# A change to a kernel

A Trainium2 kernel in Tile. Each change is traced through the code before it is run; then its result is given, and at the end why.

## The inputs

From the reference program:

~~~python
kernel_name = 'mk_decoder_preln_d2_seqx_r4_5f9f77'
~~~

The reference program's inputs, by name, type and shape:

~~~text
x: float32 [8, 112, 512]
ctx_2048: float32 [8, 375, 512]
mask_BxS2_ik0: int32 [8, 375]
mask_BxS2_bk0: bool [8, 375]
L0_attn_wq: float32 [512, 512]
L0_attn_bq: float32 [512]
L0_attn_wk: float32 [512, 512]
L0_attn_bk: float32 [512]
L0_attn_wv: float32 [512, 512]
L0_attn_bv: float32 [512]
L0_attn_wo: float32 [512, 512]
L0_attn_bo: float32 [512]
L0_xattn_Wq: float32 [512, 512]
L0_xattn_bq: float32 [512]
L0_xattn_Wk: float32 [512, 512]
L0_xattn_bk: float32 [512]
L0_xattn_Wv: float32 [512, 512]
L0_xattn_bv: float32 [512]
L0_xattn_Wo: float32 [512, 512]
L0_xattn_bo: float32 [512]
L0_xattn_ln_gamma: float32 [512]
L0_xattn_ln_beta: float32 [512]
L0_xattn_residual_scale: float32 []
L0_ffn_ln1_w: float32 [512]
L0_ffn_ln2_w: float32 [512]
L0_ffn_Wq: float32 [512, 4096]
L0_ffn_Wk: float32 [512, 512]
L0_ffn_Wv: float32 [512, 512]
L0_ffn_Wo: float32 [4096, 512]
L0_ffn_Wr: float32 [512, 32]
L0_ffn_expert_bias: float32 [32]
L0_ffn_Wg: float32 [32, 512, 256]
L0_ffn_Wu: float32 [32, 512, 256]
L0_ffn_Wd: float32 [32, 256, 512]
L0_ffn_Wsg: float32 [512, 256]
L0_ffn_Wsu: float32 [512, 256]
L0_ffn_Wsd: float32 [256, 512]
L1_attn_Wq: float32 [512, 512]
L1_attn_Wk: float32 [512, 512]
L1_attn_Wv: float32 [512, 512]
L1_attn_Wo: float32 [512, 512]
L1_attn_learnable_bias: float32 [32, 256]
L1_attn_softmax_offset: float32 [32]
L1_xattn_norm_w: float32 [512]
L1_xattn_wq: float32 [512, 512]
L1_xattn_wk: float32 [512, 512]
L1_xattn_wv: float32 [512, 512]
L1_xattn_wo: float32 [512, 512]
L1_xattn_wg: float32 [512, 512]
L1_ffn_w_gate: float32 [2048, 512]
L1_ffn_w_up: float32 [2048, 512]
L1_ffn_w_down: float32 [512, 2048]
~~~

## The kernel

This version passes the check below. Parts that the changes do not touch are left out, as marked.

~~~python
from contextlib import ExitStack, contextmanager
import numpy as np
import concourse.bass as bass
import concourse.tile as tile
from concourse import mybir
from concourse._compat import with_exitstack
from concourse.masks import make_causal_mask, make_identity
FP = mybir.dt.float32
BF = mybir.dt.bfloat16
U8 = mybir.dt.uint8
I32 = mybir.dt.int32
AF = mybir.ActivationFunctionType
ALU = mybir.AluOpType
AX = mybir.AxisListType
PSUM = bass.MemoryType.PSUM
P = 128
B, S, D = 8, 112, 512
S2 = 375
NT = B * S
NTT = NT // P
HALF = NT // 2
HB = B // 2
KC = D // P
NKC = 3
KEYS = S2 // NKC
TAIL = 96
EARLY = S2 - TAIL
NEXP, NI, TOPK = 32, 256, 8
NBLK_MIN = NT * TOPK // P
NBLK = (NT * TOPK - NEXP) // P + NEXP
NWB = 4
BLOCKS_AT_ONCE = 4
# ... lines 33 to 38 stand in the diff
    V, A, G = nc.vector, nc.scalar, nc.gpsimd
    const = ctx.enter_context(tc.tile_pool(name="const", bufs=1))
    xp = ctx.enter_context(tc.tile_pool(name="xp", bufs=1))
    wp = ctx.enter_context(tc.tile_pool(name="wp", bufs=6))
    act = ctx.enter_context(tc.tile_pool(name="act", bufs=1))
    sm = ctx.enter_context(tc.tile_pool(name="sm", bufs=3))
    work = [None]
    ps = ctx.enter_context(tc.tile_pool(name="ps", bufs=2, space=PSUM))
    @contextmanager
    def phase(name):
# ... lines 49 to 62 stand in the diff
    def load_w(src, name):
        w = wp.tile([P, 4, 512], FP, tag="w", name=name)
        nc.sync.dma_start(w, src)
        return w
    def load_row(pool, src, name):
        r = pool.tile([P, src.shape[-1]], FP, tag=name, name=name)
        nc.sync.dma_start(r, src.partition_broadcast(P))
        return r
    cols = const.tile([P, 28], FP, tag="cols", name="cols")
    nc.sync.dma_start(cols, a["cols"])
    bq0, bk0, bq1, bk1, ln1w, ln2w, normw = (cols[:, 4 * i : 4 * i + 4] for i in range(7))
    shape_consts = const.tile([P, 4 * S + P + 12], FP, tag="shape_consts", name="shape_consts")
    nc.sync.dma_start(shape_consts, a["shape_consts"])
    cos0, sin0, cos1, sin1 = (shape_consts[:, i * S : (i + 1) * S] for i in range(4))
    rot1 = shape_consts[:, 4 * S : 4 * S + P]
    mask4 = shape_consts[:, 4 * S + P : 4 * S + P + 4]
    mask8 = shape_consts[:, 4 * S + P + 4 : 4 * S + P + 12]
    ident = const.tile([P, P], FP, tag="ident", name="ident")
    make_identity(nc, ident)
    causal = const.tile([S, S], FP, tag="causal", name="causal")
    make_causal_mask(nc, causal, NEG)
    eps5 = const.tile([P, 1], FP, tag="eps5", name="eps5")
    G.memset(eps5, 1e-5)
    eps6 = const.tile([P, 1], FP, tag="eps6", name="eps6")
    G.memset(eps6, 1e-6)
    causal4 = causal.unsqueeze(1).to_broadcast([S, 4, S])
    def rsqrt(dst, src, eps, scale=1.0):
        A.activation(dst, src, AF.Sqrt, bias=eps, scale=scale)
        V.reciprocal(dst, dst)
    def row_stats(mv, src):
        st = sm.tile([P, 6], FP, tag="bn", name="bn")
        V.bn_stats(st, src)
        V.bn_aggr(mv, st)
    def layernorm_scales(src):
        mv = sm.tile([P, NTT, 2], FP, tag="mv", name="mv")
        for t in range(NTT):
            row_stats(mv[:, t, :], src[t])
        rstd = sm.tile([P, NTT], FP, tag="rstd", name="rstd")
        rsqrt(rstd, mv[:, :, 1], eps5)
        return mv, rstd
    def normed(dst, src, mv, rstd, t):
        V.tensor_scalar(dst, src, mv[:, t, 0:1], rstd[:, t : t + 1], ALU.subtract, ALU.mult)
    def transpose_tile(hT, src, t, weight=None):
        tp = tp_ps()
        for c in range(KC):
            nc.tensor.transpose(tp[:, c * P : (c + 1) * P], src[:, c * P : (c + 1) * P], ident)
        dst = hT[:, :, t * P : (t + 1) * P]
        tpv = tp.rearrange("p (c q) -> p c q", c=KC)
        if weight is None:
            A.copy(dst, tpv)
        else:
            V.tensor_tensor(dst, tpv, weight.unsqueeze(2).to_broadcast([P, KC, P]), ALU.mult)
    def layernorm_T(hT):
        mv, rstd = layernorm_scales(x)
        for t in range(NTT):
            xn = work[0].tile([P, D], FP, tag="xn", name="xn")
            normed(xn, x[t], mv, rstd, t)
            transpose_tile(hT, xn, t)
    def rmsnorm_T(hT, src, weight, eps):
        ss = sm.tile([P, NTT], FP, tag="ss", name="ss")
        for t in range(NTT):
            sq = work[0].tile([P, D], FP, tag="xn", name="sq")
            A.activation(sq, src[t], AF.Square, accum_out=ss[:, t : t + 1])
        rstd = sm.tile([P, NTT], FP, tag="rstd", name="rstd")
        rsqrt(rstd, ss, eps, scale=1.0 / D)
        for t in range(NTT):
            xn = work[0].tile([P, D], FP, tag="xn", name="xn")
# ... lines 130 to 133 left out
    def matmul_k(dst, lhs, rhs, n=KC):
        for k in range(n):
            nc.tensor.matmul(dst, lhs(k), rhs(k), start=(k == 0), stop=(k == n - 1))
    def project_T(hT, w, c, half):
        pp = mm_ps()
# ... lines 139 to 144 left out
    def project_T_all(dst, hT, w, bias=None):
# ... lines 146 to 160 left out
    def value_tile(rows, nh, dh, tag, chunks=1):
        va = work[0].tile([P, chunks, nh, dh + 1], FP, tag=tag, name=tag)
        G.memset(va[:rows, :, :, dh : dh + 1], 1.0)
        return va
    def softmax_exp(s, mx):
        V.tensor_tensor(s, s, mx.unsqueeze(2).to_broadcast(list(s.shape)), ALU.subtract)
        A.activation(s, s, AF.Exp)
    def transpose_probs(s, tag):
        tp = tp_ps()
        for j in range(4):
            nc.tensor.transpose(tp[:S, j * S : (j + 1) * S], s[:, j, :], ident[:S, :S])
        pT = work[0].tile([S, 4, S], FP, tag=tag, name=tag, bufs=3)
# ... lines 173 to 176 left out
    def attention_out(oT, b, po, dh, nh, rec):
        on = work[0].tile([S, D], FP, tag="on", name="on")
# ... lines 179 to 184 left out
        tp = tp_ps()
        for c in range(KC):
            nc.tensor.transpose(tp[:, c * S : (c + 1) * S], on[:, c * P : (c + 1) * P], ident[:S, :S])
        A.copy(
            oT[:, :, b * S : (b + 1) * S], tp[:, : KC * S].rearrange("p (c q) -> p c q", c=KC)
# ... lines 190 to 192 left out
    def project_rows(hT, w, t, n=KC):
        pp = mm_ps()
        matmul_k(pp, lambda k: hT[:, k, t * P : (t + 1) * P], lambda k: w[:, k, :], n)
        return pp
    def self_values(hT, w, b, va, nh, dh, bias=None):
        pp = mm_ps()
        matmul_k(pp[:S, :], lambda k: hT[:, k, b * S : (b + 1) * S], lambda k: w[:, k, :])
        src = pp[:S, :].rearrange("p (h e) -> p h e", e=dh)
        if bias is None:
            V.tensor_copy(va[:S, 0, :, :dh], src)
        else:
            V.tensor_tensor(
                va[:S, 0, :, :dh], src, bias[:S, :].rearrange("p (h e) -> p h e", e=dh), ALU.add
            )
    def l0_self_attention():
        wq, wk_, wv, wo = (load_w(a[n], n) for n in ("a0_wq", "a0_wk", "a0_wv", "a0_wo"))
        with phase("a0") as p0:
# ... lines 210 to 213 left out
            for t in range(NTT):
                G.tensor_tensor(x[t], x[t], bo, ALU.add)
            qT = p0.tile([P, KC, NT], FP, tag="qT", name="qT")
            kT = p0.tile([P, KC, NT], FP, tag="kT", name="kT")
            oT = p0.tile([P, KC, NT], FP, tag="oT", name="oT")
            project_T_all(qT, hT, wq, bq0)
            project_T_all(kT, hT, wk_, bk0)
            for b in range(B):
                va = value_tile(S, 16, 32, "va")
                self_values(hT, wv, b, va, 16, 32, bv)
                kbd = work[0].tile([P, KC, 4, S], FP, tag="kbd", name="kbd")
                probs = []
                for c in range(KC):
                    block_diagonal(kbd[:, c], kT[:, c, b * S : (b + 1) * S], mask4, 4)
                    sc = sc_ps()
                    nc.tensor.matmul(
                        sc[:S, : 4 * S], qT[:, c, b * S : (b + 1) * S],
                        kbd[:, c].rearrange("p j q -> p (j q)"), start=True, stop=True,
                    )
                    s = work[0].tile([S, 4, S], FP, tag="s", name="s", bufs=4)
                    V.scalar_tensor_tensor(
                        s, sc[:S, : 4 * S].rearrange("p (j q) -> p j q", j=4),
                        32.0**-0.5, causal4, ALU.mult, ALU.add,
                    )
                    mx = sm.tile([S, 4], FP, tag="mx", name="mx")
                    V.tensor_reduce(mx, s, AX.X, ALU.max)
                    softmax_exp(s, mx)
                    probs.append(s)
                po = o_ps()
                for c in range(KC):
                    pT = transpose_probs(probs[c], "pT")
                    for j in range(4):
                        h = 4 * c + j
                        nc.tensor.matmul(
                            po[:S, h // 8, h % 8 * 33 : h % 8 * 33 + 33], pT[:, j, :],
                            va[:S, 0, h, :], start=True, stop=True,
                        )
                rec = sm.tile([S, 16], FP, tag="rec", name="rec")
                V.reciprocal(rec.rearrange("p (g h) -> p g h", g=2), sums_of(po, 32, 16))
                attention_out(oT, b, po, 32, 16, rec)
            for t in range(NTT):
# ... lines 255 to 261 stand in the diff
            pp = mm_ps()
            matmul_k(pp[:, :S2], lambda k: wk_[:, k, c * P : (c + 1) * P], lambda k: cT[:, k, :])
            if bias is None:
                A.copy(kT[:, c, :], pp[:, :S2])
            else:
                A.activation(kT[:, c, :], pp[:, :S2], AF.Identity, bias=bias[:, c : c + 1])
        return kT, cT
    def context_values(cT, wv, bias):
        va = value_tile(KEYS, 16, 32, "vax", NKC)
        for kc in range(NKC):
            pp = mm_ps()
            matmul_k(
                pp[:KEYS, :], lambda k: cT[:, k, kc * KEYS : (kc + 1) * KEYS], lambda k: wv[:, k, :]
            )
            src = pp[:KEYS, :].rearrange("p (h e) -> p h e", e=32)
            if bias is None:
                V.tensor_copy(va[:KEYS, kc, :, :32], src)
            else:
                V.tensor_tensor(
                    va[:KEYS, kc, :, :32], src,
                    bias[:KEYS, :].rearrange("p (h e) -> p h e", e=32), ALU.add,
                )
        return va
    def context_average(po, c, pT, va):
        for j in range(4):
            h = 4 * c + j
            for kc in range(NKC):
                nc.tensor.matmul(
                    po[:S, h // 8, h % 8 * 33 : h % 8 * 33 + 33], pT[:, kc, j, :],
                    va[:KEYS, kc, h, :], start=(kc == 0), stop=(kc == NKC - 1),
                )
    def any_early():
        with tc.tile_pool(name="early", bufs=1) as tmp:
            return counted_early(tmp)
    def counted_early(tmp):
        mi = tmp.tile([KEYS, B, NKC], I32, tag="em", name="em")
        nc.sync.dma_start(mi.rearrange("p b k -> p (b k)"), a["c0_mask"])
        mf = tmp.tile([KEYS, B, NKC], FP, tag="emf", name="emf")
        V.tensor_copy(mf, mi)
        V.tensor_scalar(mf, mf, 0.5, None, ALU.is_gt)
        G.affine_select(
            out=mf[:, :, NKC - 1], in_=mf[:, :, NKC - 1], compare_op=ALU.is_gt, fill=0.0,
            base=KEYS - TAIL, pattern=[[0, B]], channel_multiplier=-1,
        )
        rows = tmp.tile([KEYS, 1], FP, tag="emr", name="emr")
        V.tensor_reduce(rows, mf.rearrange("p b k -> p (b k)"), AX.X, ALU.add)
        one = tmp.tile([KEYS, 1], FP, tag="emo", name="emo")
        G.memset(one, 1.0)
        pp = sc_ps()
        nc.tensor.matmul(pp[:1, :1], rows, one, start=True, stop=True)
        n0 = const.tile([1, 1], I32, tag="en0", name="en0")
        V.tensor_copy(n0, pp[:1, :1])
        m1 = tmp.tile([1, B, S2], U8, tag="em1", name="em1")
        nc.sync.dma_start(m1.rearrange("p b k -> p (b k)"), a["c1_mask"])
        f1 = tmp.tile([1, B, EARLY], FP, tag="em1f", name="em1f")
        V.tensor_copy(f1, m1[:, :, :EARLY])
        r1 = tmp.tile([1, 1], FP, tag="em1r", name="em1r")
        V.tensor_reduce(r1, f1.rearrange("p b k -> p (b k)"), AX.X, ALU.add)
# ... lines 320 to 322 left out
    def tail_contexts(pool, extra=0):
        cT = pool.tile([P, B, KC, TAIL + extra], FP, tag="cTt", name="cTt")
        for b in range(B):
            nc.sync.dma_start(cT[:, b, :, :TAIL], a["ctxT"][b][:, :, EARLY:])
        return cT
    def tail_keys(kT, cT, wk_, bias):
        for half in range(2):
            bs = slice(half * HB, (half + 1) * HB)
            for c in range(KC):
                pp = mm_ps()
                matmul_k(
                    pp[:, : HB * TAIL], lambda k: wk_[:, k, c * P : (c + 1) * P],
                    lambda k: cT[:, bs, k, :TAIL],
                )
                src = pp[:, : HB * TAIL].rearrange("p (b k) -> p b k", b=HB)
                if bias is None:
                    A.copy(kT[:, c, bs, :], src)
                else:
                    A.activation(kT[:, c, bs, :], src, AF.Identity, bias=bias[:, c : c + 1])
    def tail_average(po, c, pT, va, rows):
        for j in range(4):
            h = 4 * c + j
            nc.tensor.matmul(
                po[:S, h // 8, h % 8 * 33 : h % 8 * 33 + 33], pT[:rows, j, :], va[:rows, h, :],
                start=True, stop=True,
            )
    def l0_cross_attention(early):
        wq, wk_, wv, wo = (load_w(a[n], n) for n in ("c0_wq", "c0_wk", "c0_wv", "c0_wo"))
        with phase("c0") as p0:
            bv = load_row(p0, a["c0_bv"], "bv")
            bo = load_row(p0, a["c0_bo"], "bo")
            gamma = load_row(p0, a["c0_gamma"], "gamma")
            beta = load_row(p0, a["c0_beta"], "beta")
            rs = load_row(p0, a["c0_rs"], "rs")
            V.tensor_scalar(rs, rs, 0.0, 0.3, ALU.max, ALU.min)
            V.tensor_scalar_mul(bo, bo, rs)
            def mask_terms(src, rows, n, name):
                mi = p0.tile([rows, n], I32, tag=f"{name}i", name=f"{name}i")
                with nc.allow_non_contiguous_dma(reason="one word of each key"):
                    nc.sync.dma_start(mi, src)
                mf = p0.tile([rows, n], FP, tag=f"{name}f", name=f"{name}f")
                V.tensor_copy(mf, mi)
                V.tensor_scalar(mf, mf, 0.5, None, ALU.is_gt)
                mbias = p0.tile([rows, n], FP, tag=f"{name}b", name=f"{name}b")
                V.tensor_scalar(mbias, mf, -1.0, 50.0, ALU.add, ALU.mult)
                mscale = p0.tile([rows, n], FP, tag=f"{name}s", name=f"{name}s")
                V.tensor_scalar_mul(mscale, mf, 32.0**-0.5)
                return mbias, mscale
# ... lines 371 to 383 stand in the diff
            def finish(b, po):
                den = sm.tile([S, 16], FP, tag="den", name="den")
                V.tensor_scalar_mul(
                    den.rearrange("p (g h) -> p g h", g=2), sums_of(po, 32, 16), 1.0 + 1e-8
                )
                rec = sm.tile([S, 16], FP, tag="rec", name="rec")
                V.reciprocal(rec, den)
                attention_out(oT, b, po, 32, 16, rec)
            def from_last_keys(stay):
                mbias, mscale = mask_terms(
# ... lines 394 to 423 stand in the diff
                        sc = sc_ps()
                        nc.tensor.matmul(
                            sc[:TAIL, : 4 * S], kT[:, c, b, :],
                            qbd[:, c].rearrange("p j q -> p (j q)"), start=True, stop=True,
                        )
                        pT = work[0].tile([TAIL + 1, 4, S], FP, tag="pTt", name="pTt", bufs=3)
                        e = pT[:TAIL].rearrange("p j q -> p (j q)")
                        V.tensor_scalar(e, sc[:TAIL, : 4 * S], -lim, lim, ALU.max, ALU.min)
                        A.activation(e, e, AF.Exp, bias=mbias[:, b : b + 1],
                                     scale=mscale[:, b : b + 1])
                        A.activation(pT[TAIL:].rearrange("p j q -> p (j q)"), far[TAIL:, :], AF.Exp)
                        if pending is not None:
                            tail_average(po, *pending, va, TAIL + 1)
                        pending = c, pT
                    tail_average(po, *pending, va, TAIL + 1)
                    finish(b, po)
            def from_all_keys():
# ... lines 441 to 447 stand in the diff
                    for c in range(KC):
                        pT = work[0].tile([KEYS, NKC, 4, S], FP, tag="pTx", name="pTx")
                        for kc in range(NKC):
                            i = b * NKC + kc
                            sc = sc_ps()
                            nc.tensor.matmul(
                                sc[:KEYS, : 4 * S], kT[:, c, kc * KEYS : (kc + 1) * KEYS],
                                qbd[:, c].rearrange("p j q -> p (j q)"), start=True, stop=True,
                            )
                            e = pT[:, kc].rearrange("p j q -> p (j q)")
                            V.tensor_scalar(e, sc[:KEYS, : 4 * S], -lim, lim, ALU.max, ALU.min)
                            A.activation(e, e, AF.Exp, bias=mbias[:, i : i + 1],
                                         scale=mscale[:, i : i + 1])
                        if pending is not None:
                            context_average(po, *pending, va)
                        pending = c, pT
                    context_average(po, *pending, va)
                    finish(b, po)
            by_early(early, "c0", from_last_keys, from_all_keys)
            mv = sm.tile([P, NTT, 2], FP, tag="mv", name="mv")
            delta = [p0.tile([P, D], FP, tag=f"d{t}", name=f"d{t}") for t in range(NTT)]
            for t in range(NTT):
                pp = project_rows(oT, wo, t)
                V.scalar_tensor_tensor(delta[t], pp, rs, bo, ALU.mult, ALU.add)
                row_stats(mv[:, t, :], delta[t])
            rstd = sm.tile([P, NTT], FP, tag="rstd", name="rstd")
            rsqrt(rstd, mv[:, :, 1], eps5)
            for t in range(NTT):
                normed(delta[t], delta[t], mv, rstd, t)
                G.tensor_tensor(delta[t], delta[t], gamma, ALU.mult)
                V.tensor_tensor(x[t], x[t], delta[t], ALU.add)
    def by_early(early, name, last_keys, all_keys):
        n = nc.values_load(early[0:1, 0:1], min_val=0, max_val=B * S2)
        outer = work[0]
        with tc.If(n < 1) as no_early:
            with tc.tile_pool(name=f"{name}s", bufs=1) as stay, tc.tile_pool(name=f"{name}t", bufs=2) as w:
                work[0] = w
                last_keys(stay)
        with no_early.Else():
            with tc.tile_pool(name=f"{name}a", bufs=2) as w:
                work[0] = w
                all_keys()
        work[0] = outer
    def l0_block():
        with tc.tile_pool(name="y", bufs=1) as yp:
            y = [yp.tile([P, D], FP, tag=f"y{t}", name=f"y{t}") for t in range(NTT)]
# ... lines 494 to 500 left out
    def rope_halves(dst, pp):
        src = pp.rearrange("p (b q) -> p b q", q=S)
        qc = work[0].tile([P, HB, S], FP, tag="qc", name="qc")
        V.tensor_tensor(qc, src, cos0.unsqueeze(1).to_broadcast([P, HB, S]), ALU.mult)
        qs = work[0].tile([P, HB, S], FP, tag="qs", name="qs")
        for lo, hi in ((0, 64), (64, 0)):
            V.tensor_tensor(
                qs[lo : lo + 64], src[hi : hi + 64],
                sin0[lo : lo + 64].unsqueeze(1).to_broadcast([64, HB, S]), ALU.mult,
            )
        G.tensor_tensor(dst.rearrange("p (b q) -> p b q", q=S), qc, qs, ALU.add)
    def l0_block_attention(y):
        wk_, wv = load_w(a["f0_wk"], "f0_wk"), load_w(a["f0_wv"], "f0_wv")
        with phase("f0") as p0:
            hT = new_hT()
            rmsnorm_T(hT, y, ln1w, eps5)
            kT = p0.tile([P, 4, NT], FP, tag="kT", name="kT")
            v = p0.tile([S, B, D], FP, tag="v", name="v")
            def new_queries(hg):
                qT = p0.tile([P, 4, NT], FP, tag="qT", name="qT", bufs=2)
# ... lines 521 to 527 left out
            qT, wq = new_queries(0)
# ... lines 529 to 534 left out
            def probabilities(hg, qT, b):
                sc = sc_ps()
                tok = slice(b * S, (b + 1) * S)
                for j in range(4):
                    nc.tensor.matmul(
                        sc[:S, j * S : (j + 1) * S], qT[:, j, tok], kT[:, hg // 2, tok],
                        start=True, stop=True,
                    )
                s = work[0].tile([S, 4, S], FP, tag="s", name="s", bufs=4)
                V.scalar_tensor_tensor(
                    s, sc[:S, : 4 * S].rearrange("p (j q) -> p j q", j=4),
                    128.0**-0.5, causal4, ALU.mult, ALU.add,
                )
                mx = sm.tile([S, 4], FP, tag="mx", name="mx")
                V.tensor_reduce(mx, s, AX.X, ALU.max)
                softmax_exp(s, mx)
                den = sm.tile([S, 4], FP, tag="den", name="den")
                V.tensor_reduce(den, s, AX.X, ALU.add)
                rec = sm.tile([S, 4], FP, tag="rec", name="rec")
                V.reciprocal(rec, den)
                G.tensor_tensor(s, s, rec.unsqueeze(2).to_broadcast([S, 4, S]), ALU.mult)
                return s
            outs = o_ps()
            def average(hg, oT, b, s):
                pT = transpose_probs(s, "pT")
                po = outs[:, b % 2, :]
                kv = hg // 2
                nc.tensor.matmul(
                    po[:, : 4 * S], v[:, b, kv * P : (kv + 1) * P],
                    pT.rearrange("p j q -> p (j q)"), start=True, stop=True,
                )
                A.copy(
                    oT[:, :, b * S : (b + 1) * S], po[:, : 4 * S].rearrange("p (j q) -> p j q", j=4)
                )
            def project_out(oT, wo, t):
                V.tensor_tensor(y[t], y[t], project_rows(oT, wo, t), ALU.add)
            waiting, finished = [], []
            for hg in range(8):
                wo = load_w(a["f0_wo"][hg], "f0_wo")
                oT = p0.tile([P, 4, NT], FP, tag="oT", name="oT", bufs=2)
                if hg < 7:
                    qT_next, wq = new_queries(hg + 1)
                for b in range(B):
                    waiting.append((hg, oT, b, probabilities(hg, qT, b)))
                    if hg < 7:
                        project_queries(qT_next, wq, b)
                    if len(waiting) > 2:
                        average(*waiting.pop(0))
# ... lines 583 to 586 left out
                qT = qT_next
            for one in waiting:
# ... lines 589 to 603 left out
    def l0_block_experts(y):
        with phase("e0") as p0:
# ... lines 606 to 629 left out
            before = p0.tile([P, P], BF, tag="before", name="before")
# ... lines 631 to 661 left out
            den = p0.tile([P, NTT], FP, tag="wden", name="wden")
# ... lines 663 to 666 left out
            earlier = p0.tile([P, NTT + 1, NEXP], BF, tag="earlier", name="earlier")
# ... lines 668 to 680 left out
            more = sm.tile([NEXP, NTT], FP, tag="more", name="more")
# ... lines 682 to 705 left out
            same = p0.tile([P, NBLK - NWB], FP, tag="same", name="same")
# ... lines 707 to 749 left out
            tok = p0.tile([P, NBLK], FP, tag="tok", name="tok")
# ... lines 751 to 769 left out
            rows = [p0.tile([P, D + NEXP], FP, tag=f"hrow{i}", name=f"hrow{i}") for i in range(NWB)]
# ... lines 771 to 781 left out
            def hidden(i):
                h = rows[i % NWB]
                wgu, wd = wbuf[i % NWB]
                tp = tp_ps()
# ... lines 786 to 804 left out
            def back(i, hid, w):
                wd = wbuf[i % NWB][1]
                tp = sc_ps()
# ... lines 808 to 844 left out
    def gated(dst, wg, wu, hT):
        for half in range(2):
            tok = slice(half * HALF, (half + 1) * HALF)
# ... lines 848 to 853 left out
    def l1_self_attention():
        wq, wk_, wv, wo = (load_w(a[n], n) for n in ("a1_wq", "a1_wk", "a1_wv", "a1_wo"))
        with phase("a1") as p0:
            rows = p0.tile([S, 32, S], FP, tag="rows", name="rows")
# ... lines 858 to 881 left out
            qT = p0.tile([P, KC, NT], FP, tag="qT", name="qT")
            kT = p0.tile([P, KC, NT], FP, tag="kT", name="kT")
            oT = p0.tile([P, KC, NT], FP, tag="oT", name="oT")
            def rope16(dst, pp):
# ... lines 886 to 890 left out
                V.tensor_tensor(
                    qs, pr[:, :HALF].rearrange("p (b q) -> p b q", q=S),
                    sin1.unsqueeze(1).to_broadcast([P, HB, S]), ALU.mult,
                )
                qc = work[0].tile([P, HB, S], FP, tag="qc", name="qc")
                G.tensor_tensor(
                    qc, raw.rearrange("p (b q) -> p b q", q=S),
                    cos1.unsqueeze(1).to_broadcast([P, HB, S]), ALU.mult,
                )
                V.tensor_tensor(dst.rearrange("p (b q) -> p b q", q=S), qc, qs, ALU.add)
            for dst, w in ((qT, wq), (kT, wk_)):
                for half in range(2):
                    for c in range(KC):
                        rope16(dst[:, c, half * HALF : (half + 1) * HALF], project_T(hT, w, c, half))
            for b in range(B):
                tok = slice(b * S, (b + 1) * S)
                va = value_tile(S, 32, 16, "va")
                self_values(hT, wv, b, va, 32, 16)
                mxs = sm.tile([S, 32], FP, tag="mxs", name="mxs")
                po = o_ps()
                def probabilities(c, g, kbd):
                    h0 = 8 * c + 4 * g
                    sc = sc_ps()
                    nc.tensor.matmul(
                        sc[:S, : 4 * S], qT[:, c, tok],
                        kbd[:, 4 * g : 4 * g + 4, :].rearrange("p j q -> p (j q)"),
                        start=True, stop=True,
                    )
                    s = work[0].tile([S, 4, S], FP, tag="s", name="s", bufs=4)
                    V.scalar_tensor_tensor(
                        s, sc[:S, : 4 * S].rearrange("p (j q) -> p j q", j=4),
                        16.0**-0.5, dist[:, h0 : h0 + 4, :], ALU.mult, ALU.add,
                    )
                    mx = mxs[:, h0 : h0 + 4]
                    V.tensor_reduce(mx, s, AX.X, ALU.max)
                    V.tensor_tensor(mx, mx, off[:, h0 : h0 + 4], ALU.max)
                    softmax_exp(s, mx)
                    return h0, s
                def average(h0, s):
                    pT = transpose_probs(s, "pT")
                    for j in range(4):
                        h = h0 + j
                        nc.tensor.matmul(
                            po[:S, h // 16, h % 16 * 17 : h % 16 * 17 + 17], pT[:, j, :],
                            va[:S, 0, h, :], start=True, stop=True,
                        )
                waiting = []
                for c in range(KC):
                    kbd = work[0].tile([P, 8, S], FP, tag="kbd", name="kbd8")
                    block_diagonal(kbd, kT[:, c, tok], mask8, 8)
                    for g in range(2):
                        waiting.append(probabilities(c, g, kbd))
                        if len(waiting) > 2:
                            average(*waiting.pop(0))
                for one in waiting:
                    average(*one)
                den = sm.tile([S, 32], FP, tag="den", name="den")
                V.tensor_tensor(den, off, mxs, ALU.subtract)
                A.activation(den, den, AF.Exp)
                rec = sm.tile([S, 32], FP, tag="rec", name="rec")
                dv = den.rearrange("p (g h) -> p g h", g=2)
                V.tensor_tensor(dv, dv, sums_of(po, 16, 32), ALU.add)
                V.reciprocal(rec, den)
                attention_out(oT, b, po, 16, 32, rec)
            for t in range(NTT):
                V.tensor_tensor(x[t], x[t], project_rows(oT, wo, t), ALU.add)
    def l1_cross_attention(early):
# ... lines 958 to 963 stand in the diff
            )
            hT = new_hT()
            mv, rstd = layernorm_scales(x)
            for t in range(NTT):
                normed(xn[t], x[t], mv, rstd, t)
            rmsnorm_T(hT, xn, normw, eps6)
            gate = xn
            for t in range(NTT):
                A.activation(gate[t], project_rows(hT, wg, t), AF.Sigmoid)
            qT = p0.tile([P, KC, NT], FP, tag="qT", name="qT")
# ... lines 974 to 980 stand in the diff
                V.tensor_scalar(mbias, mbias, -1.0, -NEG, ALU.add, ALU.mult)
                return mbias, some
            def finish(b, po, some):
                rec = sm.tile([S, 16], FP, tag="rec", name="rec")
                V.reciprocal(rec.rearrange("p (g h) -> p g h", g=2), sums_of(po, 32, 16))
# ... lines 986 to 1040 stand in the diff
                    kT, cT = context_keys(b, wk_, None)
                    va = context_values(cT, wv, None)
                    mbias, some = mask_of(b, 0, "mbias")
                    po = o_ps()
                    def probabilities(c):
                        s = work[0].tile([S, 4, S2], FP, tag="sx", name="sx")
                        for j in range(4):
                            rows = slice(32 * j, 32 * j + 32)
                            sc = sc_ps()
                            nc.tensor.matmul(
                                sc[:S, :S2], qT[rows, c, tok], kT[rows, c, :], start=True, stop=True
                            )
                            V.scalar_tensor_tensor(
                                s[:, j, :], sc[:S, :S2], 32.0**-0.5, mbias, ALU.mult, ALU.add
                            )
                        mx = sm.tile([S, 4], FP, tag="mx", name="mx")
                        V.tensor_reduce(mx, s, AX.X, ALU.max)
                        softmax_exp(s, mx)
                        return c, s
                    def average(c, s):
                        pT = work[0].tile([KEYS, NKC, 4, S], FP, tag="pTx", name="pTx")
                        for kc in range(NKC):
                            tp = tp_ps()
                            for j in range(4):
                                nc.tensor.transpose(
                                    tp[:KEYS, j * S : (j + 1) * S],
                                    s[:, j, kc * KEYS : (kc + 1) * KEYS], ident[:S, :S],
                                )
                            A.copy(pT[:, kc], tp[:KEYS, : 4 * S].rearrange("p (j q) -> p j q", j=4))
                        context_average(po, c, pT, va)
                    pending = None
                    for c in range(KC):
                        now = probabilities(c)
                        if pending is not None:
                            average(*pending)
                        pending = now
                    average(*pending)
                    finish(b, po, some)
            by_early(early, "c1", from_last_keys, from_all_keys)
            for t in range(NTT):
                V.tensor_tensor(gate[t], gate[t], project_rows(oT, wo, t), ALU.mult)
                G.tensor_tensor(x[t], x[t], gate[t], ALU.add)
    def l1_feed_forward():
        with phase("f1") as p0:
# ... lines 1085 to 1087 left out
            for i in range(4):
                wg, wu = load_w(a["f1_wg"][i], "f1_wg"), load_w(a["f1_wu"][i], "f1_wu")
                for c in range(4):
                    cs = slice(c * P, (c + 1) * P)
                    gated(h[:, 4 * i + c, :], wg[:, :, cs], wu[:, :, cs], hT)
            wd = [load_w(a["f1_wd"][i], "f1_wd") for i in range(4)]
            for t in range(NTT):
                po = tp_ps()
# ... lines 1096 to 1192 left out
~~~

## The check

Each version is built for the chip and then run in the instruction-level simulator with its race detector on. The run must end, and the outputs must be finite and agree with the reference within bounds. A version can fail by a data race, a semaphore race, a deadlock, NaN or inf, wrong values, a read of memory that it has not written, or a refusal by the build. The simulator fills memory that was never written with NaN and refuses most reads of bytes that still belong to an earlier tile. Tile gives a tile its slot at its first write; tiles of one tag take their slots in the order in which the code first writes them, while other ready work may be reordered; a deadlock over slots is found when the kernel is built.

## Change 1, to the kernel above

~~~diff
--- before.py
+++ after.py
@@ -33,6 +33,7 @@
 NEG = -1.0e30
 STRUCK = -3.0e38
 LAG = 5
+HEADS = (0, 2, 1, 3)
 @with_exitstack
 def decoder(ctx: ExitStack, tc: tile.TileContext, a, out: bass.AP):
     nc = tc.nc
@@ -49,14 +50,33 @@
         with tc.tile_pool(name=name, bufs=1) as stay, tc.tile_pool(name=f"{name}w", bufs=2) as w:
             work[0] = w
             yield stay
+    pair = [ps.tile([P, 2, 512], FP, tag=f"pair{i}", name=f"pair{i}", bufs=1) for i in range(4)]
+    turns = {"mm": 0, "sc": 0, "tp": 0, "four": 0}
+    def turn(what):
+        turns[what] += 1
+        return turns[what] % 2
     def mm_ps():
-        return ps.tile([P, 512], FP, tag="mm", name="mm")
+        return pair[0][:, turn("mm"), :]
     def sc_ps():
-        return ps.tile([P, 512], FP, tag="sc", name="sc")
+        return pair[1][:, turn("sc"), :]
     def tp_ps():
-        return ps.tile([P, 512], FP, tag="tp", name="tp")
+        return pair[2][:, turn("tp"), :]
     def o_ps():
-        return ps.tile([P, 2, 512], FP, tag="o", name="o", bufs=1)
+        return pair[3]
+    def one_mm_ps():
+        return pair[0][:, 0, :]
+    def sums_ps():
+        return pair[0][:, 1, :]
+    def four_ps():
+        return pair[1 + 2 * turn("four")]
+    def four_heads(dst, lhs, rhs, n):
+        for j in range(4):
+            rows = slice(32 * j, 32 * j + 32)
+            nc.tensor.matmul(
+                dst[: lhs.shape[-1], j % 2, j // 2 * n : (j // 2 + 1) * n], lhs[rows], rhs[rows],
+                start=True, stop=True,
+            )
+        return dst[: lhs.shape[-1], :, : 2 * n]
     x = [xp.tile([P, D], FP, tag=f"x{t}", name=f"x{t}") for t in range(NTT)]
     for t in range(NTT):
         nc.sync.dma_start(x[t], a["x"][t * P : (t + 1) * P, :])
@@ -255,7 +275,7 @@
                 pp = project_rows(oT, wo, t)
                 V.tensor_tensor(x[t], x[t], pp, ALU.add)
     def context_keys(b, wk_, bias):
-        cT = work[0].tile([P, KC, S2], FP, tag="cT", name="cT")
+        cT = work[0].tile([P, KC, S2], FP, tag="cT", name="cT", bufs=1)
         nc.sync.dma_start(cT, a["ctxT"][b])
         kT = work[0].tile([P, KC, S2], FP, tag="kTx", name="kTx")
         for c in range(KC):
@@ -371,13 +391,19 @@
             lim = 50.0 * 32.0**0.5
             hT = new_hT()
             layernorm_T(hT)
+            cTt = tail_contexts(p0, 1)
+            for b in range(B):
+                ce = work[0].tile([P, KC, EARLY], FP, tag="cTe", name="cTe", bufs=1)
+                nc.sync.dma_start(ce, a["ctxT"][b][:, :, :EARLY])
+                V.tensor_reduce(cTt[:, b, :, TAIL : TAIL + 1].rearrange("p c o -> p (c o)"), ce,
+                                AX.X, ALU.add)
             for t in range(NTT):
                 G.tensor_tensor(x[t], x[t], beta, ALU.add)
             qT = p0.tile([P, KC, NT], FP, tag="qT", name="qT")
             oT = p0.tile([P, KC, NT], FP, tag="oT", name="oT")
             project_T_all(qT, hT, wq, bq1)
-            def queries_by_head(b):
-                qbd = work[0].tile([P, KC, 4, S], FP, tag="kbd", name="qbd")
+            def queries_by_head(b, bufs):
+                qbd = work[0].tile([P, KC, 4, S], FP, tag="kbd", name="qbd", bufs=bufs)
                 for c in range(KC):
                     block_diagonal(qbd[:, c], qT[:, c, b * S : (b + 1) * S], mask4, 4)
                 return qbd
@@ -394,30 +420,24 @@
                     a["c0_mask"].rearrange("p (b k) -> p b k", k=NKC)[KEYS - TAIL :, :, NKC - 1],
                     TAIL, B, "mt",
                 )
-                cT = tail_contexts(stay, 1)
-                for b in range(B):
-                    ce = work[0].tile([P, KC, EARLY], FP, tag="cTe", name="cTe")
-                    nc.sync.dma_start(ce, a["ctxT"][b][:, :, :EARLY])
-                    V.tensor_reduce(cT[:, b, :, TAIL : TAIL + 1].rearrange("p c o -> p (c o)"), ce,
-                                    AX.X, ALU.add)
                 bvs = stay.tile([TAIL + 1, D], FP, tag="bvs", name="bvs")
                 V.tensor_copy(bvs, bv[: TAIL + 1, :])
                 V.tensor_scalar_mul(bvs[TAIL:, :], bvs[TAIL:, :], float(EARLY))
                 far = stay.tile([TAIL + 1, 4 * S], FP, tag="far", name="far")
                 G.memset(far[TAIL:, :], -50.0)
                 kT = stay.tile([P, KC, B, TAIL], FP, tag="kTt", name="kTt")
-                tail_keys(kT, cT, wk_, bk1)
+                tail_keys(kT, cTt, wk_, bk1)
                 for b in range(B):
                     va = work[0].tile([TAIL + 1, 16, 33], FP, tag="vat", name="vat")
                     G.memset(va[:TAIL, :, 32:33], 1.0)
                     G.memset(va[TAIL:, :, 32:33], float(EARLY))
                     pp = mm_ps()
-                    matmul_k(pp[: TAIL + 1, :], lambda k: cT[:, b, k, :], lambda k: wv[:, k, :])
+                    matmul_k(pp[: TAIL + 1, :], lambda k: cTt[:, b, k, :], lambda k: wv[:, k, :])
                     V.tensor_tensor(
                         va[:, :, :32], pp[: TAIL + 1, :].rearrange("p (h e) -> p h e", e=32),
                         bvs.rearrange("p (h e) -> p h e", e=32), ALU.add,
                     )
-                    qbd = queries_by_head(b)
+                    qbd = queries_by_head(b, 2)
                     po = o_ps()
                     pending = None
                     for c in range(KC):
@@ -441,7 +461,7 @@
                 mbias, mscale = mask_terms(a["c0_mask"], KEYS, B * NKC, "ma")
                 for b in range(B):
                     kT, cT = context_keys(b, wk_, bk1)
-                    qbd = queries_by_head(b)
+                    qbd = queries_by_head(b, 1)
                     va = context_values(cT, wv, bv)
                     po = o_ps()
                     pending = None
@@ -958,6 +978,7 @@
         wg, wq, wk_, wv, wo = (load_w(a[n], n) for n in ("c1_wg", "c1_wq", "c1_wk", "c1_wv", "c1_wo"))
         with phase("c1") as p0:
             xn = [p0.tile([P, D], FP, tag=f"g{t}", name=f"xn{t}") for t in range(NTT)]
+            cTt = tail_contexts(p0)
             mask = p0.tile([S, B, S2], U8, tag="mask", name="mask")
             nc.sync.dma_start(
                 mask.rearrange("p b k -> p (b k)"), a["c1_mask"].partition_broadcast(S)
@@ -974,7 +995,7 @@
             oT = p0.tile([P, KC, NT], FP, tag="oT", name="oT")
             project_T_all(qT, hT, wq)
             def mask_of(b, lo, tag):
-                mbias = work[0].tile([S, S2 - lo], FP, tag=tag, name=tag)
+                mbias = work[0].tile([S, S2 - lo], FP, tag=tag, name=tag, bufs=2 if lo else 1)
                 V.tensor_copy(mbias, mask[:, b, lo:])
                 some = sm.tile([S, 1], FP, tag="some", name="some")
                 V.tensor_reduce(some, mbias, AX.X, ALU.max)
@@ -986,55 +1007,63 @@
                 V.tensor_scalar_mul(rec, rec, some)
                 attention_out(oT, b, po, 32, 16, rec)
             def from_last_keys(stay):
-                cT = tail_contexts(stay)
                 kT = stay.tile([P, KC, B, TAIL], FP, tag="kTt", name="kTt")
-                tail_keys(kT, cT, wk_, None)
+                tail_keys(kT, cTt, wk_, None)
+                pv = sums_ps()
+                def probabilities(b, c, va, mbias, some):
+                    sc = four_heads(four_ps(), qT[:, c, b * S : (b + 1) * S], kT[:, c, b, :], TAIL)
+                    s = work[0].tile([S, 4, TAIL], FP, tag="st", name="st", bufs=5)
+                    V.scalar_tensor_tensor(
+                        s.rearrange("p (i g) k -> p i (g k)", i=2), sc, 32.0**-0.5,
+                        mbias.unsqueeze(1).to_broadcast([S, 2, 2 * TAIL]), ALU.mult, ALU.add,
+                    )
+                    mx = sm.tile([S, 4], FP, tag="mx", name="mx")
+                    V.tensor_reduce(mx, s, AX.X, ALU.max)
+                    softmax_exp(s, mx)
+                    den = sm.tile([S, 4], FP, tag="den4", name="den4")
+                    V.tensor_reduce(den, s, AX.X, ALU.add)
+                    rec = sm.tile([S, 4], FP, tag="rec4", name="rec4")
+                    V.reciprocal(rec, den)
+                    V.tensor_scalar_mul(rec, rec, some)
+                    G.tensor_tensor(s, s, rec.unsqueeze(2).to_broadcast([S, 4, TAIL]), ALU.mult)
+                    return b, c, va, s
+                def average(b, c, va, s):
+                    tp = tp_ps()
+                    for j in range(4):
+                        nc.tensor.transpose(
+                            tp[:TAIL, j * S : (j + 1) * S], s[:, j, :], ident[:S, :S]
+                        )
+                    pT = work[0].tile([TAIL, 4, S], FP, tag="pTt", name="pTt", bufs=3)
+                    A.copy(pT, tp[:TAIL, : 4 * S].rearrange("p (j q) -> p j q", j=4))
+                    for i, j in enumerate(HEADS):
+                        h = 4 * c + j
+                        nc.tensor.matmul(
+                            pv[32 * j : 32 * j + 32, c * S : (c + 1) * S],
+                            va[:, 32 * h : 32 * h + 32], pT[:, i, :], start=True, stop=True,
+                        )
+                    if c % 2:
+                        A.copy(
+                            oT[:, c - 1 : c + 1, b * S : (b + 1) * S],
+                            pv[:, (c - 1) * S : (c + 1) * S].rearrange("p (c q) -> p c q", c=2),
+                        )
+                waiting = []
                 for b in range(B):
-                    tok = slice(b * S, (b + 1) * S)
-                    va = work[0].tile([TAIL, 16, 33], FP, tag="vat", name="vat")
-                    G.memset(va[:, :, 32:33], 1.0)
-                    pp = mm_ps()
-                    matmul_k(pp[:TAIL, :], lambda k: cT[:, b, k, :], lambda k: wv[:, k, :])
-                    A.copy(va[:, :, :32], pp[:TAIL, :].rearrange("p (h e) -> p h e", e=32))
-                    mbias, some = mask_of(b, EARLY, "mbt")
-                    po = o_ps()
-                    def probabilities(c):
-                        kbd = work[0].tile([P, 4, TAIL], FP, tag="kbt", name="kbt")
-                        G.tensor_tensor(
-                            kbd, kT[:, c, b, :].unsqueeze(1).to_broadcast([P, 4, TAIL]),
-                            mask4.unsqueeze(2).to_broadcast([P, 4, TAIL]), ALU.mult,
-                        )
-                        sc = sc_ps()
-                        nc.tensor.matmul(
-                            sc[:S, : 4 * TAIL], qT[:, c, tok], kbd.rearrange("p j k -> p (j k)"),
-                            start=True, stop=True,
-                        )
-                        s = work[0].tile([S, 4, TAIL], FP, tag="st", name="st", bufs=4)
-                        V.scalar_tensor_tensor(
-                            s, sc[:S, : 4 * TAIL].rearrange("p (j k) -> p j k", j=4), 32.0**-0.5,
-                            mbias.unsqueeze(1).to_broadcast([S, 4, TAIL]), ALU.mult, ALU.add,
-                        )
-                        mx = sm.tile([S, 4], FP, tag="mx", name="mx")
-                        V.tensor_reduce(mx, s, AX.X, ALU.max)
-                        softmax_exp(s, mx)
-                        return c, s
-                    def average(c, s):
-                        tp = tp_ps()
-                        for j in range(4):
-                            nc.tensor.transpose(
-                                tp[:TAIL, j * S : (j + 1) * S], s[:, j, :], ident[:S, :S]
-                            )
-                        pT = work[0].tile([TAIL, 4, S], FP, tag="pTt", name="pTt", bufs=3)
-                        A.copy(pT, tp[:TAIL, : 4 * S].rearrange("p (j q) -> p j q", j=4))
-                        tail_average(po, c, pT, va, TAIL)
-                    waiting = []
+                    va = work[0].tile([TAIL, D], FP, tag="vat", name="vat", bufs=3)
+                    pp = one_mm_ps()
+                    matmul_k(pp[:TAIL, :], lambda k: cTt[:, b, k, :], lambda k: wv[:, k, :])
+                    A.copy(va, pp[:TAIL, :])
+                    mbt, some = mask_of(b, EARLY, "mbt")
+                    mbias = work[0].tile([S, 2 * TAIL], FP, tag="mbt2", name="mbt2")
+                    V.tensor_copy(
+                        mbias.rearrange("p (g k) -> p g k", g=2),
+                        mbt.unsqueeze(1).to_broadcast([S, 2, TAIL]),
+                    )
                     for c in range(KC):
-                        waiting.append(probabilities(c))
-                        if len(waiting) > 2:
+                        waiting.append(probabilities(b, c, va, mbias, some))
+                        if len(waiting) > 3:
                             average(*waiting.pop(0))
-                    for one in waiting:
-                        average(*one)
-                    finish(b, po, some)
+                for one in waiting:
+                    average(*one)
             def from_all_keys():
                 for b in range(B):
                     tok = slice(b * S, (b + 1) * S)
~~~

### Trace

1. Hunks in order.
- `HEADS = (0, 2, 1, 3)`: a head order.
- PSUM: tags mm, sc, tp, o become `pair0`..`pair3`, each [P, 2, 512] with bufs=1. `turn` picks the bank. `one_mm_ps`, `sums_ps`, `four_ps` and `four_heads` are new.
- `context_keys`: `cT` gets bufs=1.
- c0: `cTt` and the `cTe` sums move before the If; `queries_by_head` takes bufs (2 or 1); `from_last_keys` reads `cTt`.
- c1: `cTt` moves into `p0`; `mask_of` takes bufs 2 or 1.
- c1 `from_last_keys`: no `kbd`, four K=32 score matmuls, sums applied to `s` on GpSimd, values written straight into `pv` at partitions 32j, and `waiting` crosses batches.

2. Do the banks fit? Each pair is 2 * 512 * 4 = 4096 bytes, or two banks; four pairs make eight banks. Before, mm 2, sc 2, tp 2 and o 2 also made eight. Every `[:, k, :]` slice is exactly one bank.

3. Can a rotating view overwrite a live one? The first `mm_ps()` gives bank 1, the second bank 0, the third bank 1. The third's writes follow in code the reads of the first. Dependencies through the shared tile order a TensorE write against the Vector or Scalar read of the same bank. Python traces both branches of the If, and each branch uses fixed slices, so no runtime count is involved.

4. Is `cTt` complete before `tail_keys` in c0? `tail_contexts(p0, 1)` loads columns 0..95 for each b, and `V.tensor_reduce(cTt[:, b, :, TAIL : TAIL + 1]...)` writes column 96 for all eight b. The value matmul reads `cTt[:, b, k, :]`, all 97 columns. Everything is written. In c1, extra=0 and all 96 columns come from the DMA.

5. Space in the c0 Else branch. Added: `cTt` 8*4*97*4 = 12416 and `cTe` 4*279*4 = 4464. Removed: one `cT` of 6000 and one `kbd` of 7168. Net growth is 3712 bytes.
Visible tiles: const about 3584, x 14336, wp 49152, hT presumably 14336, sm about 2500, bias rows 8224, qT and oT 28672, delta 14336, masks 512, `cTt` 12416, xn 4096, cTe 4480.
The branch pool holds cT 6000, kTx 12000, kbd 7168, vax 12672, pTx 10752 and on 4096, together 52688. The sum is near 209330, against about 208 KiB. Some tiles, hT's pool among them, are left out. The sum leans towards fitting but is not exact.

6. c1 Else branch: `cTt` adds 12288, and one `cT` and one `mbias` go. The p0 tiles are about 58300 and the branch pool about 59000; with the shared 84000 and xn 4096 this stays near 205400. It has more room than c0.

7. Do the single slots deadlock? In `from_all_keys`, the readers of `cT` for b are `context_keys` and `context_values` of the same b, both ahead of b+1. The last reader of `qbd` is the c=3 score matmul of the same b. No cycle.

8. Slots of the new tail loop. At b=0, c=0..2, `waiting` grows to 3. At c=3 it reaches 4 and one is popped. From then on three wait while a fourth `s` is written, under bufs=5. At b=1, c=0, the waiting entries use `va` of b=0 and the new one uses `va` of b=1; bufs=3 covers this. `mbt2` and `some` are read only inside `probabilities` of their own b. The final loop drains three.

9. Does the head order match? `four_heads` puts j at bank j % 2, column j // 2 * 96: bank 0 holds heads 0, 2 and bank 1 holds heads 1, 3. The view `"p (i g) k -> p i (g k)"` makes s[0..3] heads 0, 2, 1, 3. `for i, j in enumerate(HEADS)` pairs `pT[:, i, :]` with head j. At i=1, j=2 it reads va columns 32*(4c+2) and writes partitions 64..95. `oT` needs partition 32j+e of chunk c, and that is what it gets.

10. Normalisation: `den` sums over 96 keys per head, `rec` is its reciprocal times `some`, and GpSimd multiplies SBUF `s`. Rows are queries in `s`, so this equals the old scaling after the average. GpSimd touches no PSUM here.

11. `pv`: columns c*112, up to 448, fit the bank. At b=0, c=1 the copy takes columns 0..223, all four quadrants already written; c=3 takes 224..447. The c=1 matmul's start flag clears bits, not data, over bank and quadrant, and no group here accumulates later, so column 0..111 data stays. `one_mm_ps` uses the other bank. All four writers contract over 96 rows and differ only in column tile; the Trainium skill's PSUM page allows different column tiles in one bank.

12. Score matmuls. `rows = slice(32 * j, 32 * j + 32)` applies to both `lhs[rows]` and `rhs[rows]`, so j=0..3 sit on row tiles 0, 32, 64, 96. Output partitions are 0..111 each time. First call: `turn("four")` is 1, so `pair[3]`. j=0 writes bank 0 columns 0..95; j=1 writes bank 1 columns 0..95; j=2 writes bank 0 columns 96..191; j=3 writes bank 1 columns 96..191. The next call does the same in `pair[1]`, and so does the last (b=7, c=3).

13. Does anything separate j=0 from j=2? Between them stands only j=1, on row tile 32, which blocks neither. The Vector read of `sc` comes after all four. The Trainium skill (TensorE: Matmul & The Clock Gate) has matmuls on distinct row groups start about 4 ns apart and overlap. Its PSUM page says two TensorE writes from different row tiles of one tiling mode to one bank and quadrant collide. Here bank 0 takes row tiles 0 and 64 in quadrants 0..3, and bank 1 takes 32 and 96. Tile gives two TensorE instructions queue order only, which does not cover row tiles. Alternating banks separates neighbours but not j from j+2.

14. Was this so before? The old tail used one K=128 matmul over `kbd`. `from_all_keys` has row slices too, but each goes to its own `sc_ps()`, and head 2 reuses head 0's bank only after the Vector read of head 0. The missing wait is therefore new.

15. Other operands: `sc` is one PSUM input of [112, 2, 192], and `mbias` in SBUF is the second. Start partitions 0, 32, 64, 96 are legal for the 32-partition slices here. The `pT` copy reads 96 written partitions.

16. Weighing: head order, data coverage and slots hold; c0 space is tight but seems to fit. The unclosed place is `four_heads`, where j=0 and j=2, then j=1 and j=3, write one bank from different row tiles with no wait. The forecast is a PSUM bank conflict in the c1 tail branch, with the doubt that the detector may accept matmuls in queue order.

Verdict before the run: it fails with a data race (chance of passing: 45 in 100).

### Result

The version failed with a data race.

~~~text
PsumBankConflict: PSUM bank conflict (core 0): PE WRITE(pair3_76) and the earlier PE WRITE(pair3_76) both use PSUM bank 6, partitions 0-31, and nothing orders them: the earlier instruction is PE instruction #3890 and engine PE is only synchronized with PE instructions through #3885. PSUM collision: two Tensor Engine matmuls from different row tiles (stationary operands at SBUF partitions 0 and 64, tiling mode 32x128) write the same PSUM bank quadrant (partitions 0-111 and 0-111) without ordering. The PE array runs different row tiles of one tiling mode concurrently; on trn2 this is NRT error 1004 (PSUM_COLLISION) at 4 or more fp32 columns per matmul and silently wrong sums at 1-2 columns.
Prior Instruction I-11752 :  PE Matmult out=[dt.float32@pair3_76_set:[[1024, 112], [1, 96]]] in=[dt.float32@kTt_11698_set:[[3072, 32], [1, 96]], dt.float32@qT_11635_set:[[3584, 32], [1, 112]]] start_tensor_calc=True stop_tensor_calc=True tile_size=(32, 128) tile_position=(0, 0) 
Current Instruction I-11754 :  PE Matmult out=[dt.float32@pair3_76_set+96:[[1024, 112], [1, 96]]] in=[dt.float32@kTt_11698_set+196608:[[3072, 32], [1, 96]], dt.float32@qT_11635_set+229376:[[3584, 32], [1, 112]]] start_tensor_calc=True stop_tensor_calc=True tile_size=(32, 128) tile_position=(64, 0)  update:S[PE_49]+=3
~~~

## Trying a fix

Step 13 found it: I-11752 and I-11754 are j=0 and j=2, row tiles 0 and 64, both in bank 6 of `pair3`, at columns 0 and 96. A repair must give each row tile its own bank; only those of `pair[1]` and `pair[3]` together supply four.

~~~diff
--- before.py
+++ after.py
@@ -69,13 +69,13 @@
         return pair[0][:, 1, :]
     def four_ps():
-        return pair[1 + 2 * turn("four")]
+        return pair[1], pair[3]
     def four_heads(dst, lhs, rhs, n):
         for j in range(4):
             rows = slice(32 * j, 32 * j + 32)
             nc.tensor.matmul(
-                dst[: lhs.shape[-1], j % 2, j // 2 * n : (j // 2 + 1) * n], lhs[rows], rhs[rows],
+                dst[j % 2][: lhs.shape[-1], j // 2, :n], lhs[rows], rhs[rows],
                 start=True, stop=True,
             )
-        return dst[: lhs.shape[-1], :, : 2 * n]
+        return [d[: lhs.shape[-1], :, :n] for d in dst]
     x = [xp.tile([P, D], FP, tag=f"x{t}", name=f"x{t}") for t in range(NTT)]
     for t in range(NTT):
@@ -1014,8 +1014,9 @@
                     sc = four_heads(four_ps(), qT[:, c, b * S : (b + 1) * S], kT[:, c, b, :], TAIL)
                     s = work[0].tile([S, 4, TAIL], FP, tag="st", name="st", bufs=5)
-                    V.scalar_tensor_tensor(
-                        s.rearrange("p (i g) k -> p i (g k)", i=2), sc, 32.0**-0.5,
-                        mbias.unsqueeze(1).to_broadcast([S, 2, 2 * TAIL]), ALU.mult, ALU.add,
-                    )
+                    for i in range(2):
+                        V.scalar_tensor_tensor(
+                            s[:, 2 * i : 2 * i + 2, :], sc[i], 32.0**-0.5,
+                            mbias.rearrange("p (g k) -> p g k", g=2), ALU.mult, ALU.add,
+                        )
                     mx = sm.tile([S, 4], FP, tag="mx", name="mx")
                     V.tensor_reduce(mx, s, AX.X, ALU.max)
~~~

Each row tile now has one bank, and the next chunk writes it only after the Vector read of the previous scores. `pair[1]` holds heads 0 and 2, `pair[3]` heads 1 and 3, so `s` keeps the order of `HEADS`. Nothing else in this tail loop uses these pairs, and SBUF sizes stay the same. Each `s` now has two writers. The main risk is a second fault further on, in the column-tiled `pv` writes or in values. Chance of passing: 86 in 100.

The patched version passed the check.

The run confirms that one bank per row tile removes the conflict; the patched version was not run on a chip. The patch cures the fault. It gives up the alternation of `pair[1]` and `pair[3]` between chunks, so a chunk's scores now wait for the Vector reads of the previous chunk's. "A repair must give each row tile its own bank" is too strong: a Vector read between the writes also orders them, as in `from_all_keys`. "Each `s` now has two writers" counts only the two Vector instructions that fill it from the scores: `softmax_exp` and `G.tensor_tensor` write `s` too, as before the patch.

## Why change 1 failed

The rule goes by bank and quadrant, so disjoint columns do not help. It comes from the Trainium skill's PSUM page, and queue order on TensorE does not meet it across row tiles.

The same fault is to be expected on a chip. That page reports error 1004 for different row tiles of one tiling mode in one bank and quadrant at 4 or more fp32 columns, and each matmul here has 96. This version was not run on a chip.

The trace in hindsight. The forecast was right. Steps 12 and 13 decided it, and both hold. The result settles step 16's doubt that the detector might accept matmuls in queue order: across these row tiles it does not. Step 5's sum rests on left-out lines ("hT presumably 14336"). The failing version was itself built and reached the race detector, so that space doubt is settled as well. The pass of the patched version bears out for this check what steps 9 to 11 say of the head order, the normalisation and `pv`.

To carry over. When one K=128 matmul is split into K=32 matmuls on row slices, list row tile, bank and quadrants for every pair of matmuls with no wait between them, not just for neighbours. Without such a wait or an explicit drain, different row tiles of one tiling mode that write the same quadrants need different banks even where their columns are disjoint.
